# A change to a kernel

A Trainium2 kernel in raw Bass. Each change is traced through the code before it is run; then its result is given, and at the end why.

## The inputs

From the reference program:

~~~python
kernel_name = 'mk_xattn_seq_d4_seqx_r4_e2b37e'
~~~

The reference program's inputs, by name, type and shape:

~~~text
x: float32 [2, 1024, 256]
ctx_1024: float32 [2, 77, 256]
itok_BxS_0_255: int32 [2, 1024]
mask_Bx1x1xS2_if1: int32 [2, 1, 1, 77]
L0_xattn_w_qkv: float32 [256, 768]
L0_xattn_b_qkv: float32 [768]
L0_xattn_w_ckv: float32 [256, 512]
L0_xattn_b_ckv: float32 [512]
L0_xattn_g1: float32 [256]
L0_xattn_be1: float32 [256]
L0_xattn_g2: float32 [256]
L0_xattn_be2: float32 [256]
L0_xattn_gf: float32 [256]
L0_xattn_bf: float32 [256]
L0_xattn_w1: float32 [256, 1024]
L0_xattn_b1: float32 [1024]
L0_xattn_w2: float32 [1024, 256]
L0_xattn_b2: float32 [256]
L1_xattn_Wq: float32 [3, 256, 256]
L1_xattn_bq: float32 [3, 256]
L1_xattn_Wk: float32 [3, 256, 256]
L1_xattn_bk: float32 [3, 256]
L1_xattn_Wv: float32 [3, 256, 256]
L1_xattn_bv: float32 [3, 256]
L1_xattn_gamma: float32 [3, 256]
L1_xattn_beta: float32 [3, 256]
L1_xattn_Wff: float32 [3, 256, 256]
L1_xattn_bff: float32 [3, 256]
L2_xattn_gamma_q: float32 [256]
L2_xattn_gamma_kv: float32 [256]
L2_xattn_Wq: float32 [256, 256]
L2_xattn_Wk: float32 [256, 256]
L2_xattn_Wv: float32 [256, 256]
L2_xattn_Wo: float32 [256, 256]
L3_xattn_wv: float32 [16, 16]
L3_xattn_wk: float32 [16, 16]
L3_xattn_wq: float32 [16, 16]
L3_xattn_w_out: float32 [256, 256]
L3_xattn_b_out: float32 [256]
L3_xattn_g1: float32 [256]
L3_xattn_beta1: float32 [256]
L3_xattn_w_ff1: float32 [256, 1024]
L3_xattn_b_ff1: float32 [1024]
L3_xattn_w_ff2: float32 [1024, 256]
L3_xattn_b_ff2: float32 [256]
L3_xattn_g2: float32 [256]
L3_xattn_beta2: float32 [256]
~~~

## The kernel

This version passes the check below. Parts that the changes do not touch are left out, as marked.

~~~python
from contextlib import ExitStack
import concourse.bass as bass
from concourse import mybir
F32 = mybir.dt.float32
F32R = mybir.dt.float32r
BF16 = mybir.dt.bfloat16
I32 = mybir.dt.int32
ALU = mybir.AluOpType
ACT = mybir.ActivationFunctionType
AX = mybir.AxisListType
ds = bass.ds
B, T, D, F, SC = 2, 1024, 256, 1024, 77
P = 128
TOK = B * T
NT = TOK // P
TB = T // P
CH = 512
NC = TOK // CH
KT = D // P
ROWS_L0 = ["bv", "bcv", "b2", "g2", "be2"]
ROWS_L1 = ["bv0", "bv1", "bv2", "gamma0", "gamma1", "gamma2", "beta0", "beta1", "beta2", "bff0", "bff1", "bff2"]
ROWS_L3 = ["bout", "g1", "beta1", "bff2", "g2", "beta2"]
COLS = {"L0q": 0, "L0k": 2, "L0c": 4, "L0f": 6, "L1q": 14, "L1k": 20, "L3f": 26, "g1": 34, "be1": 36,
        "gf": 38, "bf": 40, "gamma": 42, "beta": 48, "gq": 54, "L3g1": 56, "L3beta1": 58}
NCOLS = 60
# ... lines 26 to 30 left out
K_RUNS = [(0, 3), (1, 3), (2, 3)]
K16 = 96
M_ROWS = 3
# ... lines 34 to 41 left out
        self.step, self.var_ready, self.std_ready, self.scale_ready, self.normed, self.weighted, self.finished = s
class TurnSems:
    def __init__(self, s):
        self.turned, self.taken = s
class SquareSems:
    def __init__(self, s):
        self.product2, self.taken2 = s
class FeedForwardSems:
    def __init__(self, s):
        self.hid_product, self.hid_ready, self.hid_high, self.hid_split, self.hid_used, self.added, \
# ... lines 52 to 58 stand in the diff
        self.stored, self.v_stored, self.first_part = s[7:11], s[11:15], s[15]
class AttentionSems:
# ... lines 61 to 65 left out
class WindowSems:
    def __init__(self, s):
        (self.ctx_moments, self.ctx_rooted, self.ctx_scaled, self.ctx_turned, self.ctx_taken, self.kv_product,
         self.kv_copied, self.kv_split, self.moments, self.rooted, self.scaled, self.turned, self.taken, self.q_product,
         self.q_taken, self.k_gathered, self.k_used, self.v_gathered, self.v_taken, self.weighed, self.summed,
         self.o_turned, self.o_taken, self.o_product, self.added) = s
class HotSems:
    def __init__(self, s):
# ... lines 74 to 80 stand in the diff
         self.v_ready, self.encoded, self.keyed, self.diagonal, self.scored, self.centred, self.raised, self.summed,
         self.weighed, self.p_turned, self.p_taken, self.valued, self.added) = s[0:20]
# ... lines 83 to 85 left out
        self.mms, self.n, self.func, self.bias, self.reverse, self.dst = mms, n, func, bias, reverse, dst
class ValueItem:
    def __init__(self, mms, p, row, g, dst):
        self.mms, self.p, self.row, self.g, self.dst = mms, p, row, g, dst
# ... lines 90 to 92 left out
        self.first, self.last, self.index = first, last, index
# ... lines 94 to 96 left out
        self.window, self.scale, self.masked, self.query_mask = window, scale, masked, query_mask
# ... lines 98 to 106 left out
def program(nc, ctx, a, out):
    def sb(name, shape, dt=F32):
        return ctx.enter_context(nc.sbuf_tensor(name, shape, dt))
    def lasting(prefix, n):
        return [ctx.enter_context(nc.semaphore(f"{prefix}_{i}")) for i in range(n)]
    sets = [[ctx.enter_context(nc.semaphore(f"set{r}_{i}")) for i in range(SEMAPHORES)] for r in range(3)]
    taken = {}
    def sems(stage, kind, count):
        n = taken.get(stage, 0)
        taken[stage] = n + count
        assert taken[stage] <= SEMAPHORES
        return kind(sets[stage % 3][n:n + count])
    def dram(name, shape, dt):
        return nc.dram_tensor(name, shape, dt, kind="Internal").ap()
    X = sb("x_res", [P, NT, D])
    Y = sb("y_tok", [P, NT * D])
    XT = sb("x_feat", [P, NT * D])
    WA = sb("w_even", [P, 6656])
    WB = sb("w_odd", [P, 4096])
    RA = sb("rows_even", [P, len(ROWS_L3) + 1, D])
    RB = sb("rows_odd", [P, len(ROWS_L1), D])
    STK = sb("stacks", [P, 2, 8192], F32R)
    VS = sb("v_group", [P, 2, 1152])
    OT = sb("o_feat", [P, CH])
    OD = sb("o_denom", [64, CH])
    SCR = sb("scratch", [P, CH])
    MB = sb("mask_rows", [P, TOK], BF16)
    COL = sb("cols", [P, NCOLS])
    CTXN = sb("ctx_tok", [P, B, D])
    CTXT = sb("ctx_feat", [P, KT, B * SC])
    ID = sb("ident", [P, P])
# ... lines 138 to 142 left out
    ONES_ROW = sb("ones_row", [1, P])
# ... lines 144 to 147 left out
    RS = sb("rstd", [P, NT])
    NB = sb("minus_mean_rstd", [P, NT])
# ... lines 150 to 152 left out
    MP = sb("neg_max_parts", [32, 3, 3, P], BF16)
    MPR = sb("neg_max_parts_r", [16, 3, 2, P], F32R)
# ... lines 155 to 157 left out
    KB = sb("key_bias", [P, NT])
    QM = sb("query_mask", [P, NT])
# ... lines 160 to 164 left out
    PS = ctx.enter_context(nc.psum_tensor("banks", [P, 8, CH], F32))
    X2 = X[:, :, :].rearrange("p t d -> p (t d)")
    Y3 = Y[:, :].rearrange("p (t d) -> p t d", d=D)
    XTF = XT[:, :].rearrange("p (k n) -> p k n", k=KT)
    PSUMS = XT[:, :].rearrange("p (c r h n) -> p c r h n", c=2, r=2, h=2)[:, :, 1]
    PB = XT[:, :].rearrange("p (s r h n) -> p s r h n", s=2, r=2, h=2)
# ... lines 171 to 179 left out
    def next_stage(e, who):
# ... lines 181 to 183 left out
        if who == "gpsimd":
            for sem in sets[(stages[who] - 1) % 3][0:taken.get(stages[who] - 1, 0)]:
                e.sem_clear(sem)
    def need(e, sem, value):
        if not (isinstance(value, int) and value <= 0):
            e.wait_ge(sem, value)
# ... lines 190 to 195 left out
    W3 = Weights(w1=wview(WA, 0, KT, F), w2=wview(WA, 2048, F // P, D), out=wview(WA, 4096, KT, D),
                         bd=[WA[:, 4608 + 128 * j:4608 + 128 * (j + 1)] for j in range(5)])
    def row(R, names, name):
        return R[:, names.index(name), :]
# ... lines 200 to 260 left out
    def ln(stage):
        return sems(stage, NormSems, 7)
    def four(src3, c, p=P):
        return src3[0:p, 4 * c:4 * c + 4, :]
    def wide(r):
        return r.unsqueeze(1).broadcast_to([P, 4, D])
    def ln_steps(e, s, src, mode, eps, add=None, weighted=None, arrived=None):
        def statistics(c):
            if arrived is not None:
                e.wait_ge(arrived[c], 16)
            if add is not None:
                e.tensor_tensor(four(src, c), four(src, c), four(add, c), ALU.add)
                e.drain()
            for t in range(4 * c, 4 * c + 4):
                e.bn_stats(STATS[:, t, :], src[:, t, :])
            e.drain()
            for t in range(4 * c, 4 * c + 4):
                e.bn_aggr(MV[:, t, :], STATS[:, t, :])
            e.drain()
            v = slice(4 * c, 4 * c + 4)
            mean, var = MV[:, v, 0], MV[:, v, 1]
            if mode == "rms":
                e.tensor_tensor(VE[:, v], mean, mean, ALU.mult)
                e.drain()
                e.scalar_tensor_tensor(VE[:, v], VE[:, v], eps, var, ALU.add, ALU.add).then_inc(s.var_ready, 1)
            elif mode == "unbiased":
                e.tensor_scalar(VE[:, v], var, D / (D - 1.0), None, ALU.mult).then_inc(s.var_ready, 1)
            else:
                e.tensor_scalar(VE[:, v], var, eps, None, ALU.add).then_inc(s.var_ready, 1)
        def scales(c):
            v = slice(4 * c, 4 * c + 4)
            e.wait_ge(s.std_ready, c + 1)
            if mode == "unbiased":
                e.tensor_scalar(SD[:, v], SD[:, v], eps, None, ALU.add)
                e.drain()
            if mode == "rms":
                e.reciprocal(RS[:, v], SD[:, v]).then_inc(s.scale_ready, 1)
                return
            e.reciprocal(RS[:, v], SD[:, v])
            e.drain()
            e.scalar_tensor_tensor(NB[:, v], MV[:, v, 0], -1.0, RS[:, v], ALU.mult, ALU.mult).then_inc(s.scale_ready, 1)
        def add_bias(c):
            e.wait_ge(s.weighted, c + 1)
            e.tensor_tensor(four(weighted[0], c), four(weighted[0], c), wide(weighted[1]), ALU.add).then_inc(s.finished, 1)
        return statistics, scales, add_bias
    def ln_vector(e, s, src, mode, eps, add=None, weighted=None, arrived=None):
        statistics, scales, add_bias = ln_steps(e, s, src, mode, eps, add, weighted, arrived)
        for c in range(NC + 1):
            if c < NC:
                statistics(c)
            if c > 0:
                scales(c - 1)
            if weighted and c > 2:
                add_bias(c - 3)
        if weighted:
            for c in range(NC - 2, NC):
                add_bias(c)
    def ln_gpsimd(e, s, z, g, dst):
        for c in range(NC):
            e.wait_ge(s.normed, c + 1)
            e.tensor_tensor(four(dst, c), four(z, c), wide(g), ALU.mult).then_inc(s.weighted, 1)
    def square_root(e, s, c):
        v = slice(4 * c, 4 * c + 4)
        e.wait_ge(s.var_ready, c + 1)
        e.activation(SD[:, v], VE[:, v], ACT.Sqrt).then_inc(s.std_ready, 1)
    def normalise(e, s, c, src, dst, mode):
        e.wait_ge(s.scale_ready, c + 1)
        for t in range(4 * c, 4 * c + 4):
            z = e.activation(dst[:, t, :], src[:, t, :], ACT.Identity, scale=RS[:, t:t + 1],
                             bias=0.0 if mode == "rms" else NB[:, t:t + 1])
        z.then_inc(s.normed, 1)
    def ln_scalar(e, s, src, dst, mode, tn=None, cols=None):
        for c in range(NC + 2):
            if c < NC:
                square_root(e, s, c)
            if 0 < c <= NC:
                normalise(e, s, c - 1, src, dst, mode)
            if tn is not None and c > 1:
                take_turned(e, tn, c - 2, cols)
    def turn_chunk(e, s, c, src, ready=None):
# ... lines 341 to 348 left out
    def take_turned(e, s, c, cols=None):
# ... lines 350 to 356 left out
    def turn_tensor(e, s, src, ready=None):
        for c in range(NC):
            turn_chunk(e, s, c, src, ready)
    def turn_scalar(e, s, cols=None):
        for c in range(NC):
            take_turned(e, s, c, cols)
    def turn_square_tensor(e, tn, sq, w, src, ready=None):
        for c in range(NC + 1):
            if c < NC:
                turn_chunk(e, tn, c, src, ready)
            if c > 0:
                e.wait_ge(tn.taken, 2 * c)
                square_tensor(e, sq, w, range(2 * c - 2, 2 * c))
    def tokens(src3):
        return lambda t, k: src3[:, t, k * P:(k + 1) * P]
    def turn_ctx_tensor(e, s, src, ready=None, value=1):
# ... lines 373 to 387 left out
    VT = [SCR[:, :], OT[:, :], VS[:, 1, P:P + CH], VS[:, 1, P + CH:P + 2 * CH]]
# ... lines 389 to 392 left out
        nf = nv = 0
# ... lines 394 to 425 left out
        def step(ins):
            nonlocal steps
            ins.then_inc(s.step, 1)
            steps += 1
            e.wait_ge(s.step, steps)
# ... lines 431 to 474 left out
        nf = nv = 0
# ... lines 476 to 502 left out
    def project(stage):
        return sems(stage, ProjectSems, 16)
    def q_items(b, w, off, dst, bias, func, diag=False):
        its = []
        for half in range(T // CH):
# ... lines 508 to 517 left out
    def c_items(w, off, dst, bias, func, diag=False):
# ... lines 519 to 541 left out
    def vc_items(w, off, rowv, dst, ngroup, diag=False):
# ... lines 543 to 552 left out
    def attention(stage, dh, groups, ctx_keys=False, self_keys=False, causal=False, window=False, scale=1.0,
                  masked=False, query_mask=False, constants_kept=False):
# ... lines 555 to 560 left out
        A.turn = 3
# ... lines 562 to 625 left out
        turn = sum(count(k + 1) for k in range(A.turn)) if A.loop else 0
# ... lines 627 to 925 left out
    def attention_scalar(e, A):
        s = A.s
        def run(i, r):
# ... lines 929 to 931 left out
            for t in A.tiles:
                for pair in range(A.pairs):
# ... lines 934 to 939 left out
                    if A.window:
                        e.activation(dst, dst, ACT.Square, scale=A.scale).then_inc(s.p_ready, 1)
                    else:
# ... lines 943 to 947 left out
                        e.activation(dst, PS[:, 2 * (st % 2):2 * (st % 2) + 2, 0:CH - t.q0], ACT.Exp, scale=A.scale,
                                     bias=bias).then_inc(s.p_ready, 1)
        each_step(A, e, run)
    def attention_vector(e, A):
# ... lines 952 to 956 left out
        def gate(t, r, g):
# ... lines 958 to 961 left out
            e.scalar_tensor_tensor(PB[:, t.index % 2, r, :, :], PS[:, 2 * (st % 2):2 * (st % 2) + 2, :], 0.0, win,
                                   ALU.max, ALU.mult).then_inc(s.gated, 1)
        def part_of_max(i, n, bank, g):
            kind, h, qt, half = A.chunks[i]
# ... lines 966 to 968 left out
            if kind == "ctx":
                src = PS[:, bank, 0:qt * 80].rearrange("p (j n) -> p j n", j=qt)[:, :, 0:SC]
                if A.masked and A.dh == 64:
# ... lines 972 to 975 left out
                    src = tmp
                e.tensor_reduce(maxf[:, h:h + qt, 2], src, AX.X, ALU.max).then_inc(s.chunk_free, 1)
            elif A.masked:
                qt, half = qt[0]
                k0 = g // (A.n // B) * T + half * CH
                e.tensor_tensor_reduce(scratch, PS[:, bank, :], MB[:, k0:k0 + CH], 1.0, LOWEST, ALU.add, ALU.max,
                                       maxp[:, h, qt, half:half + 1]).then_inc(s.chunk_free, 1)
            else:
                at = 0
                for qt, half in qt:
                    wide = min(CH, (qt + 1) * P - half * CH)
# ... lines 987 to 993 left out
        def split_max(v, bank):
# ... lines 995 to 998 left out
            e.tensor_scalar(mt, PS[0:w, bank, 0:P], -1.0, None, ALU.mult).then_inc(s.chunk_free, 1)
            e.drain()
            if A.dh == 16:
                p2, p3 = (MP[0:w, v, k, :] for k in (1, 2))
# ... lines 1003 to 1006 left out
                e.tensor_tensor(p3, mt, p2, ALU.subtract).then_inc(s.max_split, 1)
            else:
                e.tensor_tensor(MPR[0:w, v, 1, :], mt, p1.bitcast(F32), ALU.subtract).then_inc(s.max_split, 1)
# ... lines 1010 to 1021 left out
        def output(w, n, bank, g, c):
# ... lines 1023 to 1032 left out
            dst = Y[:, :].rearrange("p (b c j g w) -> p b c j g w", b=B, c=2, j=4, g=per)[
                :, ds(b, 1), c, :, ds(g % per, 1), :].rearrange("p o j q (h w) -> p (o j q) h w", h=A.nh)
            rc = RC[:, 0:4 * A.nh].rearrange("p (j h) -> p j h", j=4).unsqueeze(3).broadcast_to([P, 4, A.nh, A.dh])
            e.tensor_tensor(dst, o[:, :, :, 0:A.dh], rc, ALU.mult).then_inc(s.chunk_free, 1)
        def run(i, r):
            g = i * A.turn + r
            for idx, items in enumerate(numbered(A, i, r)):
# ... lines 1040 to 1042 left out
                for w, dg, k, n, bank in items:
                    if w == "C":
                        last = A.nt0 if k == 0 else A.nt
                        e.wait_ge(s.pv_tile, (g + dg) * A.nt + last)
# ... lines 1047 to 1050 left out
                        e.tensor_copy(OT[:, :], PS[:, 4 + k if A.dh == 16 else 4, :]).then_inc(s.copied, 1)
# ... lines 1052 to 1060 left out
    HID = [SCR[:, :], OT[:, :]]
    W_H, W_L = (STK1[:, 4096 * i:4096 * (i + 1)] for i in range(2))
# ... lines 1063 to 1078 stand in the diff
        if c < NC:
# ... lines 1080 to 1102 stand in the diff
                o = PS[:, 4 + 2 * (c % 2) + t // 2, t % 2 * D:(t % 2 + 1) * D]
                ts = slice(t * P, (t + 1) * P)
                for h, w in ((HID_H, w2h), (HID_H, w2l), (HID_L, w2h)):
                    mm = e.matmul(o, h[:, i % 4, ts], w[:, m, :], start=m == 0 and t % 2 == 0 and h is HID_H and w is w2h,
                                  stop=m == MT_F - 1 and h is HID_L, skip_group_check=True)
            mm.then_inc(s.hid_used, 1)
        n = NC * MT_F
# ... lines 1110 to 1171 stand in the diff
            for t in range(2):
                for k in range(KT):
                    tt = 2 * j + t
# ... lines 1175 to 1197 stand in the diff
    REP = WF[:, 640:640 + KT * B * NK].rearrange("p (k b n) -> p k b n", k=KT, b=B)
# ... lines 1199 to 1205 stand in the diff
    DK = WA[:, 6272:6528].bitcast(BF16).rearrange("p (j n) -> p j n", j=4)
    LPART = [STK1[:, at:at + 1024].rearrange("p (k n) -> p k n", k=2) for at in (8192, 9216, 12288, 13312)]
# ... lines 1208 to 1215 left out
    def context_tensor(e, s):
        e.wait_ge(ld.w1a, 80)
        for m in range(KT):
            for k in range(KT):
                mm = e.matmul(PS[:, m, 0:B * SC], W1[0]["k"][:, k, m * P:(m + 1) * P], CTXT[:, k, :],
                              start=k == 0, stop=k == KT - 1)
        mm.then_inc(s.key_product, 1)
        ones, bias = ONES_ROW[0:1, 0:KROWS], row(RB, ROWS_L1, "bv0")
# ... lines 1224 to 1246 stand in the diff
        own, other = (VB[0:KROWS, :, :, 64 * i:64 * (i + 1)] for i in range(2))
        gap = KROWS - SC
        e.affine_select(out=own, in_=own, compare_op=ALU.is_ge, fill=0.0, base=SC - 1,
                        pattern=[[0, B], [-gap, 3], [0, 64]], channel_multiplier=-1)
        e.affine_select(out=other, in_=other, compare_op=ALU.is_ge, fill=0.0, base=-SC,
                        pattern=[[0, B], [gap, 3], [0, 64]], channel_multiplier=1)
    def zeros_vector(e, s):
        e.tensor_reduce(KC[0:SC, :], CTXN[0:SC, :, :], AX.X, ALU.add)
        e.drain()
        e.tensor_scalar(KZ[0:SC, 0:B], KC[0:SC, :], 0.0, None, ALU.is_equal).then_inc(s.zeros_found, 1)
    def zeros_gpsimd(e, s):
        e.wait_ge(s.zeros_found, 1)
        for b in range(B):
            e.tensor_scalar(DM[0:SC, b, :].rearrange("p (h n) -> p h n", h=4),
                            IDB[0:SC, 0:SC].unsqueeze(1).broadcast_to([SC, 4, SC]), KZ[0:SC, b:b + 1], NEG1 * 8,
                            ALU.mult, ALU.mult)
    def layer_numbers(front):
        turns, features, values = {}, {}, {}
        def add(table, key, use=True):
# ... lines 1266 to 1290 left out
    def layer_tensor(e, s, nm, l, front, items):
        turns, features, values = layer_numbers(front)
        depth = 1 if front else 4
        def turn(kind, c, src):
            for k in range(KT):
                n = turns[kind, c, k]
                need(e, s.taken, n - 1)
                for j in range(4):
                    m = e.transpose(PS[:, 2 + n % 2, j * P:(j + 1) * P], src[:, 4 * c + j, k * P:(k + 1) * P], ID[:, :])
                m.then_inc(s.turned, 1)
        def turn_mask(c):
# ... lines 1302 to 1304 left out
            for j in range(4):
                m = e.matmul(PS[:, 2 + n % 2, j * P:(j + 1) * P], ONEB[:, :], DK[:, j, :], start=True, stop=True,
                             skip_group_check=True)
            m.then_inc(s.turned, 1)
        def feature(kind, c, j, mms, ready):
            n = features[kind, c, j]
            e.wait_ge(s.taken, turns[ready, c, KT - 1] + 1)
# ... lines 1312 to 1318 left out
        def projected(c, j):
            feature("f", c, j, items.features[c][j].mms, "enc")
        def value(c, j):
            n = values["v", c, j]
            e.wait_ge(s.taken, turns["enc", c, KT - 1] + 1)
# ... lines 1324 to 1328 left out
        def forward(c, p):
            n = values["ff", c, p]
            e.wait_ge(s.taken, turns["y", c, KT - 1] + 1)
# ... lines 1332 to 1338 left out
        def scores(t):
# ... lines 1340 to 1344 left out
            for m in range(KT):
                mm = e.matmul(PS[:, 5, 2 * SC * m:2 * SC * (m + 1)], QT[:, c % 2, m, j * P:(j + 1) * P],
                              KBD[:, m, b, :], start=False, stop=True, skip_group_check=True)
            mm.then_inc(s.scored, 1)
# ... lines 1349 to 1401 left out
        def take(kind, c, cols=None):
# ... lines 1403 to 1471 left out
        statistics, scales, add_bias = ln_steps(e, nm, X, "unbiased", 1e-8, add=None if front else Y3,
                                                weighted=(X, row(RB, ROWS_L1, f"beta{l}")))
# ... lines 1474 to 1670 left out
        def turn(u):
            need(e, s.taken, u)
            for i in range(2):
                for k in range(KT):
                    m = e.transpose(PS[:, 4, k * D + i * P:k * D + (i + 1) * P], X[:, 2 * u + i, k * P:(k + 1) * P], ID[:, :])
            m.then_inc(s.turned, 1)
# ... lines 1677 to 1703 left out
        def project_out(u):
            e.wait_ge(s.o_taken, u + 1)
            need(e, s.added, u)
            for i in range(2):
                for k in range(KT):
                    m = e.matmul(PS[:, 7, i * D:(i + 1) * D], OU[:, u % 2, k, i * P:(i + 1) * P], W2["o"][:, k, :],
                                 start=k == 0, stop=k == KT - 1, skip_group_check=True)
            m.then_inc(s.o_product, 1)
# ... lines 1712 to 1798 left out
    def window_vector(e, s):
# ... lines 1800 to 1812 left out
        def scale(c):
# ... lines 1814 to 1823 left out
        def weigh(u):
# ... lines 1825 to 1835 left out
            e.tensor_tensor(WN[:, u % 2].rearrange("p (t j h) -> p t j h", t=2, j=NEAR), w,
                            DEN.unsqueeze(2).broadcast_to([P, 2, NEAR, 16]), ALU.mult).then_inc(s.weighed, 1)
        def add(u):
            e.wait_ge(s.o_product, u + 1)
            x = X[:, 2 * u:2 * u + 2, :]
            e.tensor_tensor(x, x, PS[:, 7, :].rearrange("p (t n) -> p t n", t=2), ALU.add).then_inc(s.added, 1)
# ... lines 1842 to 1853 left out
        e.tensor_tensor(KV_L[0:SC], KV_F[0:SC], KV_H[0:SC].bitcast(F32), ALU.subtract).then_inc(s.kv_split, 1)
# ... lines 1855 to 1877 left out
            e.drain()
            e.tensor_tensor(o, o, v[:, 2, :], ALU.add).then_inc(s.summed, 1)
# ... lines 1880 to 1903 stand in the diff
    sections0 = [(q_items(b, W0.qkv, 0, q3_dst, COLS["L0q"], ID_F) + q_items(b, W0.qkv, D, k3_dst, COLS["L0k"], ID_F),
                  v_items(b, W0.qkv, 2 * D, bv0, V16, 4, 1)) for b in range(B)]
    sections0[0] = (c_items(W0.ckv, 0, c3_dst, COLS["L0c"], ID_F) + sections0[0][0],
# ... lines 1907 to 1920 left out
    r3 = lambda n: RA[:, ROWS_L3.index(n), :]
    gkv = RA[:, len(ROWS_L3), :]
    col = lambda scale, bias, l=0: (COLS[scale] + 2 * l, None if bias is None else COLS[bias] + 2 * l)
    block = ctx.enter_context(nc.Block())
    @block.sync
    def _(e):
        nxt = lambda: next_stage(e, "sync")
# ... lines 1928 to 1932 left out
        project_sync(e, p0, sections0, 3, False, at0)
        nxt()
        attention_sync(e, at0)
# ... lines 1936 to 1942 stand in the diff
        nxt()
        attention_sync(e, at1[1])
# ... lines 1945 to 1957 left out
        nxt()
        nxt()
# ... lines 1960 to 1967 stand in the diff
            e.wait_ge(ln3o.finished, c + 1)
            e.dma_start(o[:, 4 * c:4 * c + 4, :], X[:, 4 * c:4 * c + 4, :]).then_inc(ld.out, 16)
        e.wait_ge(ld.out, 16 * NC)
    @block.gpsimd
    def _(e):
        nxt = lambda: next_stage(e, "gpsimd")
        load_pool(e)
        nxt()
        nxt()
        clear_slots(e, at0)
# ... lines 1978 to 1988 stand in the diff
        e.memset(WA[:, 4608:4992], 0.0).then_inc(ld.cleared, 1)
        attention_gpsimd(e, at1[1])
# ... lines 1991 to 1998 left out
        window_gpsimd(e, wd)
        nxt()
        nxt()
# ... lines 2002 to 2012 stand in the diff
        nxt()
        turn_ctx_tensor(e, tn0c, CTXN)
        turn_tensor(e, tn0, tokens(Y3), ln0.normed)
        nxt()
        project_tensor(e, p0, sections0)
# ... lines 2018 to 2027 stand in the diff
        attention_tensor(e, at1[1])
        nxt()
        layer_tensor(e, ly[1], ln1[1], 1, False, items1[1])
# ... lines 2031 to 2037 left out
        turn_tensor(e, tn3, tokens(X))
        nxt()
        project_tensor(e, p3, sections3)
# ... lines 2041 to 2051 stand in the diff
        nxt()
        turn_ctx_scalar(e, tn0c)
        ln_scalar(e, ln0, X, Y3, "layer", tn0, col("g1", "be1"))
        nxt()
        project_scalar(e, p0, sections0, 3)
# ... lines 2057 to 2068 stand in the diff
        attention_scalar(e, at1[1])
        nxt()
        layer_scalar(e, ly[1], ln1[1], 1, False)
# ... lines 2072 to 2079 left out
        turn_scalar(e, tn3)
        nxt()
        project_scalar(e, p3, sections3, 3)
# ... lines 2083 to 2094 stand in the diff
        nxt()
        ln_vector(e, ln0, X, "layer", 1e-5, arrived=ld.x_chunks)
        nxt()
        project_vector(e, p0, sections0, 3, False)
# ... lines 2099 to 2110 stand in the diff
        attention_vector(e, at1[1])
        nxt()
        layer_vector(e, ly[1], ln1[1], 1, False, items1[1])
# ... lines 2114 to 2118 left out
        square_vector(e, sq1, leaky=row(RB, ROWS_L1, "bff2"))
# ... lines 2120 to 2124 left out
        nxt()
        project_vector(e, p3, sections3, 3, False)
# ... lines 2127 to 2137 stand in the diff
    from concourse.bass_utils import run_bass_kernel_spmd
    g = {k: np.asarray(v) for k, v in inputs.items()}
    l0, l1, l2, l3 = (lambda n, p=f"L{i}_xattn_": g[p + n] for i in range(4))
    cols = lambda v: v.reshape(-1, P).T
# ... lines 2142 to 2171 left out
~~~

## The check

Each version is built for the chip and then run in the instruction-level simulator with its race detector on. The run must end, and the outputs must be finite and agree with the reference within bounds. A version can fail by a data race, a semaphore race, a deadlock, NaN or inf, wrong values, a read of memory that it has not written, or a refusal by the build. The simulator fills memory that was never written with NaN and refuses most reads of bytes that still belong to an earlier tile. The race detector takes semaphore waits and drains, with what follows from them, as order. Queue order serves between TensorE's matmuls and transposes, except in the row-tile case below; on another engine it does not order a compute instruction's write after an earlier compute instruction's read, whatever the distance. It also counts as data races, when nothing orders them, two engines on one PSUM bank and 32-partition quadrant, reads included; two matmuls from different row tiles of one tiling mode into one bank and quadrant; and two Pool instructions in which different Q7 cores both read or both write the same 16 partitions, the cores being counted from each operand's start partition. A wait on an engine's compute instruction covers its earlier compute instructions. Most reads of SBUF or PSUM bytes last written under another tensor's name are refused, padding included.

## Change 1, to the kernel above

~~~diff
--- before.py
+++ after.py
@@ -52,7 +52,7 @@
             self.x_high, self.x_split = s
 class SplitSems:
     def __init__(self, s):
-        self.w_high, = s
+        self.w_high, self.w_low = s
 class ProjectSems:
     def __init__(self, s):
         self.product, self.evacuated, self.split, self.step, self.v_product, self.v_taken, self.v_ready = s[0:7]
@@ -74,7 +74,7 @@
         self.squared, = s
 class ContextSems:
     def __init__(self, s):
-        self.key_product, self.value_product, self.values_ready, self.zeros_found = s
+        self.key_product, self.keys_ready, self.value_product, self.values_ready, self.zeros_found = s
 class LayerSems:
     def __init__(self, s):
         (self.turned, self.taken, self.f_product, self.f_taken, self.split, self.v_product, self.v_taken,
@@ -1063,16 +1063,20 @@
     XH, XL = (STK1[:, 8192 + 2048 * i:8192 + 2048 * (i + 1)].rearrange("p (s k n) -> p s k n", s=2, k=KT) for i in range(2))
     HID_H, HID_L = (STK1[:, 12288 + 2048 * i:12288 + 2048 * (i + 1)].rearrange("p (s n) -> p s n", s=4) for i in range(2))
     MT_F = F // P
-    def split_weights_scalar(e, s, w):
-        for i in range(8):
+    def split_high(e, s, w, half):
+        for i in range(4 * half, 4 * half + 4):
             a = slice(CH * i, CH * (i + 1))
             h = e.activation(W_H[:, a], w[:, a], ACT.Copy)
         h.then_inc(s.w_high, 1)
-    def split_weights_gpsimd(e, s, w):
-        e.wait_ge(s.w_high, 1)
-        e.tensor_tensor(W_L, w, W_H.bitcast(F32), ALU.subtract)
-    def split_tokens_scalar(e, s, c):
+    def split_low(e, s, w, half):
+        e.wait_ge(s.w_high, half + 1)
+        for i in range(4 * half, 4 * half + 4):
+            a = slice(CH * i, CH * (i + 1))
+            h = e.tensor_tensor(W_L[:, a], w[:, a], W_H[:, a].bitcast(F32), ALU.subtract)
+        h.then_inc(s.w_low, 1)
+    def split_tokens_scalar(e, s, tn, c):
         if c < NC:
+            e.wait_ge(tn.taken, KT * (c + 1))
             need(e, s.hid_product, (c - 1) * MT_F)
             e.activation(XH[:, c % 2], XTF[:, :, c * CH:(c + 1) * CH], ACT.Copy).then_inc(s.x_high, 1)
     def split_tokens_vector(e, s, c):
@@ -1080,23 +1084,27 @@
             e.wait_ge(s.x_high, c + 1)
             e.tensor_tensor(XL[:, c % 2], XTF[:, :, c * CH:(c + 1) * CH], XH[:, c % 2].bitcast(F32), ALU.subtract)\
                 .then_inc(s.x_split, 1)
-    def ffn_tensor(e, s):
+    def ffn_tensor(e, s, sp, between):
         w1h, w1l = (w[:, 0:2048].rearrange("p (k n) -> p k n", k=KT) for w in (W_H, W_L))
         w2h, w2l = (w[:, 2048:4096].rearrange("p (m n) -> p m n", m=MT_F) for w in (W_H, W_L))
         def hidden(i):
             c, m = divmod(i, MT_F)
-            need(e, s.hid_high, i - 3)
+            need(e, s.hid_high, i - 2)
+            if i == 0:
+                e.wait_ge(sp.w_low, 1)
             if m == 0:
                 e.wait_ge(s.x_split, c + 1)
             ms = slice(m * P, (m + 1) * P)
             for k in range(KT):
                 for w, x in ((w1h, XH), (w1h, XL), (w1l, XH)):
-                    mm = e.matmul(PS[:, i % 4, :], w[:, k, ms], x[:, c % 2, k, :],
+                    mm = e.matmul(PS[:, i % 3, :], w[:, k, ms], x[:, c % 2, k, :],
                                   start=k == 0 and w is w1h and x is XH, stop=k == KT - 1 and w is w1l)
             mm.then_inc(s.hid_product, 1)
         def second(i):
             c, m = divmod(i, MT_F)
             e.wait_ge(s.hid_split, i + 1)
+            if i == 0:
+                e.wait_ge(sp.w_low, 2)
             if m == 0:
                 need(e, s.added, 2 * (c - 1))
             for t in range(4):
@@ -1110,62 +1118,262 @@
         for i in range(n + 3):
             if i < n:
                 hidden(i)
+                between(*divmod(i, MT_F))
             if i >= 3:
                 second(i - 3)
-    def ffn_scalar(e, s, func, col, last=None):
-        split_tokens_scalar(e, s, 0)
+    def ffn_scalar(e, s, func, col, between):
         for i in range(NC * MT_F):
-            if i % MT_F == 2:
-                split_tokens_scalar(e, s, i // MT_F + 1)
             e.wait_ge(s.hid_product, i + 1)
             need(e, s.hid_split, i - 1)
             m = i % MT_F
             bias = COL[:, col + m:col + m + 1]
-            e.activation(HID[i % 2], PS[:, i % 4, :], func, bias=bias).then_inc(s.hid_ready, 1)
+            e.activation(HID[i % 2], PS[:, i % 3, :], func, bias=bias).then_inc(s.hid_ready, 1)
             need(e, s.hid_used, i - 3)
-            e.activation(HID_H[:, i % 4, :], PS[:, i % 4, :], func, bias=bias).then_inc(s.hid_high, 1)
-            if last is not None and i > MT_F:
-                if m == 5:
-                    square_root(e, last, i // MT_F - 1)
-                if m == 6:
-                    normalise(e, last, i // MT_F - 1, X, Y3, "layer")
-        if last is not None:
-            square_root(e, last, NC - 1)
-            normalise(e, last, NC - 1, X, Y3, "layer")
-    def add_row(e, r):
-        e.tensor_tensor(X[:, :, :], X[:, :, :], r.unsqueeze(1).broadcast_to([P, NT, D]), ALU.add)
-        e.drain()
-    def ffn_vector(e, s, b2, last=None):
-        if last is not None:
-            statistics, scales, add_bias = ln_steps(e, last, X, "layer", 1e-5, weighted=(X, r3("beta2")))
-        split_tokens_vector(e, s, 0)
-        add_row(e, b2)
-        def add_sums(c):
-            e.wait_ge(s.hid_used, (c + 1) * MT_F)
-            for k in range(2):
-                x = X[:, 4 * c + 2 * k:4 * c + 2 * k + 2, :]
-                e.tensor_tensor(x, x, PS[:, 4 + 2 * (c % 2) + k, :].rearrange("p (t d) -> p t d", t=2), ALU.add)\
-                    .then_inc(s.added, 1)
+            e.activation(HID_H[:, i % 4, :], PS[:, i % 3, :], func, bias=bias).then_inc(s.hid_high, 1)
+            between(*divmod(i, MT_F))
+    def ffn_vector(e, s, between):
         for i in range(NC * MT_F):
-            if i % MT_F == 2:
-                split_tokens_vector(e, s, i // MT_F + 1)
             e.wait_ge(s.hid_high, i + 1)
             e.tensor_tensor(HID_L[:, i % 4, :], HID[i % 2], HID_H[:, i % 4, :].bitcast(F32), ALU.subtract)\
                 .then_inc(s.hid_split, 1)
-            if i % MT_F == 4 and i > MT_F:
-                add_sums(i // MT_F - 1)
-                if last is not None:
-                    e.drain()
-                    statistics(i // MT_F - 1)
-            if last is not None and i > MT_F and i % MT_F == 5:
-                scales(i // MT_F - 1)
-            if last is not None and i > MT_F and i % MT_F == 7:
-                add_bias(i // MT_F - 1)
-        add_sums(NC - 1)
-        if last is not None:
-            e.drain()
-            for step in (statistics, scales, add_bias):
-                step(NC - 1)
+            between(*divmod(i, MT_F))
+    def add_sums(e, s, c):
+        e.wait_ge(s.hid_used, (c + 1) * MT_F)
+        for k in range(2):
+            x = X[:, 4 * c + 2 * k:4 * c + 2 * k + 2, :]
+            e.tensor_tensor(x, x, PS[:, 4 + 2 * (c % 2) + k, :].rearrange("p (t d) -> p t d", t=2), ALU.add)\
+                .then_inc(s.added, 1)
+    def add_row_to(e, c, r):
+        e.tensor_tensor(four(X, c), four(X, c), wide(r), ALU.add)
+    def turn_alone(e, s, c, ks, src):
+        for k in ks:
+            need(e, s.taken, 2 * c + k)
+            for j in range(4):
+                t = e.transpose(PS[:, 3, j * P:(j + 1) * P], src[:, 4 * c + j, k * P:(k + 1) * P], ID[:, :])
+            t.then_inc(s.turned, 1)
+    BOTH = range(KT)
+    def take_alone(e, s, c, ks, cols):
+        for k in ks:
+            e.wait_ge(s.turned, 2 * c + k + 1)
+            scale, bias = cols or (None, None)
+            e.activation(XTF[:, k, c * CH:(c + 1) * CH], PS[:, 3, :], ACT.Identity,
+                         scale=1.0 if scale is None else COL[:, scale + k:scale + k + 1],
+                         bias=0.0 if bias is None else COL[:, bias + k:bias + k + 1]).then_inc(s.taken, 1)
+    def gain_gpsimd(e, s, c, g, dst):
+        e.wait_ge(s.normed, c + 1)
+        e.tensor_tensor(four(dst, c), four(Y3, c), wide(g), ALU.mult).then_inc(s.weighted, 1)
+    def first_ffn_tensor(e, s, sp, cs, nf, tn):
+        context_tensor(e, cs)
+        e.wait_ge(nf.normed, 1)
+        turn_alone(e, tn, 0, BOTH, Y3)
+        e.wait_ge(cs.keys_ready, 1)
+        e.wait_ge(cs.values_ready, B)
+        def between(c, m):
+            if m in (4, 5) and c + 1 < NC:
+                e.wait_ge(nf.normed, c + 2)
+                turn_alone(e, tn, c + 1, (m - 4,), Y3)
+        ffn_tensor(e, s, sp, between)
+    def first_ffn_scalar(e, s, sp, cs, n2, nf, tn):
+        cols = (COLS["gf"], COLS["bf"])
+        split_high(e, sp, W0_FF, 0)
+        square_root(e, n2, 0)
+        normalise(e, n2, 0, X, Y3, "layer")
+        split_high(e, sp, W0_FF, 1)
+        context_keys_scalar(e, cs)
+        square_root(e, n2, 1)
+        square_root(e, nf, 0)
+        normalise(e, nf, 0, Y3, Y3, "layer")
+        normalise(e, n2, 1, X, Y3, "layer")
+        context_values_scalar(e, cs)
+        take_alone(e, tn, 0, BOTH, cols)
+        split_tokens_scalar(e, s, tn, 0)
+        def between(c, m):
+            if m == 1 and c + 2 < NC:
+                square_root(e, n2, c + 2)
+            if m == 2 and c + 1 < NC:
+                square_root(e, nf, c + 1)
+            if m == 3 and c + 1 < NC:
+                normalise(e, nf, c + 1, Y3, Y3, "layer")
+            if m == 4 and c + 2 < NC:
+                normalise(e, n2, c + 2, X, Y3, "layer")
+            if m in (5, 6) and c + 1 < NC:
+                take_alone(e, tn, c + 1, (m - 5,), cols)
+            if m == 6 and c + 1 < NC:
+                split_tokens_scalar(e, s, tn, c + 1)
+        ffn_scalar(e, s, ACT.Gelu, COLS["L0f"], between)
+    def first_ffn_vector(e, s, zs, n2, nf):
+        statistics, scales, add_bias = ln_steps(e, n2, X, "layer", 1e-5, add=Y3, weighted=(Y3, row(RA, ROWS_L0, "be2")))
+        statistics_f, scales_f, _ = ln_steps(e, nf, Y3, "layer", 1e-5)
+        b2 = row(RA, ROWS_L0, "b2")
+        def second_norm(c):
+            add_bias(c)
+            e.drain()
+            statistics_f(c)
+        statistics(0)
+        scales(0)
+        statistics(1)
+        second_norm(0)
+        scales(1)
+        scales_f(0)
+        add_row_to(e, 0, b2)
+        split_tokens_vector(e, s, 0)
+        def between(c, m):
+            if m == 0 and c + 2 < NC:
+                statistics(c + 2)
+            if m == 1 and c + 1 < NC:
+                second_norm(c + 1)
+            if m == 2 and c + 1 < NC:
+                scales_f(c + 1)
+            if m == 3 and c + 2 < NC:
+                scales(c + 2)
+            if m == 4 and c > 0:
+                add_sums(e, s, c - 1)
+            if m == 5 and c + 1 < NC:
+                add_row_to(e, c + 1, b2)
+            if m == 6 and c + 1 < NC:
+                split_tokens_vector(e, s, c + 1)
+            if m == 7 and c == 0:
+                zeros_vector(e, zs)
+        ffn_vector(e, s, between)
+        add_sums(e, s, NC - 1)
+    def first_ffn_gpsimd(e, sp, cs, zs, n2):
+        g2 = row(RA, ROWS_L0, "g2")
+        split_low(e, sp, W0_FF, 0)
+        for c in range(NC):
+            gain_gpsimd(e, n2, c, g2, Y3)
+            if c == 0:
+                split_low(e, sp, W0_FF, 1)
+            if c == 1:
+                context_gpsimd(e, cs)
+        zeros_gpsimd(e, zs)
+    def last_ffn_tensor(e, s, sp, to, sq, nm, tz):
+        def free(turned_out, projected, turned_z):
+            need(e, to.taken, turned_out)
+            need(e, sq.taken2, projected)
+            need(e, tz.taken, turned_z)
+        def turn(ts, c, ks, counts):
+            for k in ks:
+                free(counts[0] + (k if ts is to else 0), counts[1], counts[2] + (k if ts is tz else 0))
+                for j in range(4):
+                    t = e.transpose(PS[:, 3, j * P:(j + 1) * P], Y3[:, 4 * c + j, k * P:(k + 1) * P], ID[:, :])
+                t.then_inc(ts.turned, 1)
+        def turn_out(c, ks, turned_z):
+            turn(to, c, ks, (2 * c, 2 * c, turned_z))
+        def turn_z(c, ks, turned_out):
+            e.wait_ge(nm.normed, c + 1)
+            turn(tz, c, ks, (turned_out, turned_out, 2 * c))
+        def project_out(c, p, turned_z):
+            free(2 * c + 2, 2 * c + p, turned_z)
+            for i in range(2):
+                t = 4 * c + 2 * p + i
+                for k in range(KT):
+                    m = e.matmul(PS[:, 3, i * D:(i + 1) * D], XTF[:, k, t * P:(t + 1) * P], W3.out[:, k, :],
+                                 start=k == 0, stop=k == KT - 1, skip_group_check=True)
+            m.then_inc(sq.product2, 1)
+        for c in range(2):
+            turn_out(c, BOTH, 0)
+            project_out(c, 0, 0)
+            project_out(c, 1, 0)
+        turn_z(0, BOTH, 4)
+        def between(c, m):
+            if m in (0, 1) and c + 2 < NC:
+                turn_out(c + 2, (m,), 2 * c + 2)
+            if m in (3, 4) and c + 2 < NC:
+                project_out(c + 2, m - 3, 2 * c + 2)
+            if m in (5, 6) and c + 1 < NC:
+                turn_z(c + 1, (m - 5,), 2 * min(c + 3, NC))
+        ffn_tensor(e, s, sp, between)
+    def last_ffn_scalar(e, s, sp, to, nm, tz, last):
+        cols = (COLS["L3g1"], COLS["L3beta1"])
+        split_high(e, sp, W3_FF, 0)
+        take_alone(e, to, 0, BOTH, None)
+        split_high(e, sp, W3_FF, 1)
+        square_root(e, nm, 0)
+        take_alone(e, to, 1, BOTH, None)
+        normalise(e, nm, 0, X, Y3, "layer")
+        take_alone(e, tz, 0, BOTH, cols)
+        split_tokens_scalar(e, s, tz, 0)
+        def between(c, m):
+            if m in (1, 2) and c + 2 < NC:
+                take_alone(e, to, c + 2, (m - 1,), None)
+            if m == 1 and c + 1 < NC:
+                square_root(e, nm, c + 1)
+            if m == 3 and c + 1 < NC:
+                normalise(e, nm, c + 1, X, Y3, "layer")
+            if m == 4 and c > 0:
+                square_root(e, last, c - 1)
+            if m in (6, 7) and c + 1 < NC:
+                take_alone(e, tz, c + 1, (m - 6,), cols)
+            if m == 7 and c + 1 < NC:
+                split_tokens_scalar(e, s, tz, c + 1)
+            if m == 5 and c > 0:
+                normalise(e, last, c - 1, X, Y3, "layer")
+        ffn_scalar(e, s, ACT.Relu, COLS["L3f"], between)
+        square_root(e, last, NC - 1)
+        normalise(e, last, NC - 1, X, Y3, "layer")
+    def last_ffn_vector(e, s, sq, nm, last):
+        statistics, scales, add_bias = ln_steps(e, nm, X, "layer", 1e-5, weighted=(X, r3("beta1")))
+        statistics_o, scales_o, add_bias_o = ln_steps(e, last, X, "layer", 1e-5, weighted=(X, r3("beta2")))
+        def add_projected(c, p):
+            n = 2 * c + p
+            e.wait_ge(sq.product2, n + 1)
+            x = X[:, 2 * n:2 * n + 2, :]
+            e.tensor_tensor(x, x, PS[:, 3, :].rearrange("p (t d) -> p t d", t=2), ALU.add).then_inc(sq.taken2, 1)
+        def attention_added(c):
+            for p in range(2):
+                add_projected(c, p)
+            e.drain()
+        def rows_added(c):
+            add_bias(c)
+            e.drain()
+            add_row_to(e, c, r3("bff2"))
+        for c in range(2):
+            add_row_to(e, c, r3("bout"))
+        e.drain()
+        attention_added(0)
+        statistics(0)
+        scales(0)
+        attention_added(1)
+        for c in range(2, NC):
+            add_row_to(e, c, r3("bout"))
+        rows_added(0)
+        split_tokens_vector(e, s, 0)
+        def between(c, m):
+            if m == 0 and c + 1 < NC:
+                statistics(c + 1)
+            if m == 1 and c + 1 < NC:
+                scales(c + 1)
+            if m in (3, 4) and c + 2 < NC:
+                add_projected(c + 2, m - 3)
+            if m == 4 and c > 0:
+                add_sums(e, s, c - 1)
+                e.drain()
+                statistics_o(c - 1)
+            if m == 5 and c + 1 < NC:
+                rows_added(c + 1)
+            if m == 4 and c > 0:
+                scales_o(c - 1)
+            if m == 7 and c + 1 < NC:
+                split_tokens_vector(e, s, c + 1)
+            if m == 0 and c > 1:
+                add_bias_o(c - 2)
+        ffn_vector(e, s, between)
+        add_bias_o(NC - 2)
+        add_sums(e, s, NC - 1)
+        e.drain()
+        statistics_o(NC - 1)
+        scales_o(NC - 1)
+        add_bias_o(NC - 1)
+    def last_ffn_gpsimd(e, sp, nm, last):
+        split_low(e, sp, W3_FF, 0)
+        split_low(e, sp, W3_FF, 1)
+        gain_gpsimd(e, nm, 0, r3("g1"), X)
+        for c in range(NC):
+            if c + 1 < NC:
+                gain_gpsimd(e, nm, c + 1, r3("g1"), X)
+            if c > 0:
+                gain_gpsimd(e, last, c - 1, r3("g2"), X)
+        gain_gpsimd(e, last, NC - 1, r3("g2"), X)
     def square_tensor(e, s, w, pairs_of_tiles):
         for j in pairs_of_tiles:
             need(e, s.taken2, j - 3)
@@ -1175,23 +1383,18 @@
                     m = e.matmul(PS[:, j % 4, t * D:(t + 1) * D], XTF[:, k, tt * P:(tt + 1) * P], w[:, k, :],
                                  start=k == 0, stop=k == KT - 1, skip_group_check=True)
             m.then_inc(s.product2, 1)
-    def square_vector(e, s, bias=None, leaky=None):
-        if bias is not None:
-            add_row(e, bias)
+    def square_vector(e, s, leaky):
         for j in range(NT // 2):
             e.wait_ge(s.product2, j + 1)
             o = PS[:, j % 4, :].rearrange("p (t d) -> p t d", t=2)
             x = X[:, 2 * j:2 * j + 2, :]
-            if leaky is None:
-                e.tensor_tensor(x, x, o, ALU.add).then_inc(s.taken2, 1)
-            else:
-                y = SCR[:, :].rearrange("p (t d) -> p t d", t=2)
-                z = OT[:, :].rearrange("p (t d) -> p t d", t=2)
-                e.tensor_tensor(y, o, leaky.unsqueeze(1).broadcast_to([P, 2, D]), ALU.add).then_inc(s.taken2, 1)
-                e.drain()
-                e.scalar_tensor_tensor(z, y, 0.2, y, ALU.mult, ALU.max)
-                e.drain()
-                e.tensor_tensor(x, x, z, ALU.add)
+            y = SCR[:, :].rearrange("p (t d) -> p t d", t=2)
+            z = OT[:, :].rearrange("p (t d) -> p t d", t=2)
+            e.tensor_tensor(y, o, leaky.unsqueeze(1).broadcast_to([P, 2, D]), ALU.add).then_inc(s.taken2, 1)
+            e.drain()
+            e.scalar_tensor_tensor(z, y, 0.2, y, ALU.mult, ALU.max)
+            e.drain()
+            e.tensor_tensor(x, x, z, ALU.add)
     WF = WA
     KBD = WF[:, 0:616].rearrange("p (m b n) -> p m b n", m=KT, b=B)
     NK = 4 * SC + 1
@@ -1199,7 +1402,7 @@
     VB = WF[:, 640:640 + 768].rearrange("p (b j n) -> p b j n", b=B, j=3)
     PTURN = WF[:, 1408:1408 + 768].rearrange("p (s j n) -> p s j n", s=2, j=3)
     QT = WF[:, 2560:2560 + 2048].rearrange("p (s m n) -> p s m n", s=2, m=KT)
-    DM = WF[:, 4608:4608 + 308].bitcast(BF16).rearrange("p (b n) -> p b n", b=B)
+    DM = MB[:, 1424:1424 + 616].rearrange("p (b n) -> p b n", b=B)
     PROB = [SCR[:, 0:NK], OT[:, 0:NK]]
     KROWS = 103
     LBUF = WA[:, 5248:6272].rearrange("p (s n) -> p s n", s=2)
@@ -1224,23 +1427,25 @@
         for b in range(B):
             for j in range(3):
                 cols = slice(64 * j, 64 * j + P)
-                o = PS[0:KROWS, 2 + b, j * P:(j + 1) * P]
+                o = PS[0:KROWS, 4 + b, j * P:(j + 1) * P]
                 for k in range(KT):
                     e.matmul(o, REP[:, k, b, KROWS * j:KROWS * (j + 1)], W1[0]["v"][:, k, cols], start=k == 0, stop=False,
                              skip_group_check=True)
                 mm = e.matmul(o, ones, bias[0:1, cols], start=False, stop=True, skip_group_check=True)
         mm.then_inc(s.value_product, 1)
-    def context_scalar(e, s):
+    def context_keys_scalar(e, s):
         e.wait_ge(s.key_product, 1)
         for m in range(KT):
             for h in range(2):
                 rows = slice(64 * h, 64 * h + 64)
                 at = COLS["L1k"] + m
-                e.activation(KBD[rows, m, :, SC * h:SC * (h + 1)], PS[rows, m, 0:B * SC].rearrange("p (b n) -> p b n", b=B),
-                             ACT.Relu, bias=COL[rows, at:at + 1])
+                last = e.activation(KBD[rows, m, :, SC * h:SC * (h + 1)],
+                                    PS[rows, m, 0:B * SC].rearrange("p (b n) -> p b n", b=B), ACT.Relu, bias=COL[rows, at:at + 1])
+        last.then_inc(s.keys_ready, 1)
+    def context_values_scalar(e, s):
         e.wait_ge(s.value_product, 1)
         for b in range(B):
-            e.activation(VB[0:KROWS, b], PS[0:KROWS, 2 + b, 0:3 * P].rearrange("p (j n) -> p j n", j=3), ACT.Relu)\
+            e.activation(VB[0:KROWS, b], PS[0:KROWS, 4 + b, 0:3 * P].rearrange("p (j n) -> p j n", j=3), ACT.Relu)\
                 .then_inc(s.values_ready, 1)
     def context_gpsimd(e, s):
         e.wait_ge(s.values_ready, B)
@@ -1880,24 +2085,23 @@
     turn = lambda n: sems(n, TurnSems, 2)
     sq = lambda n: sems(n, SquareSems, 2)
     ff = lambda n: sems(n, FeedForwardSems, 8)
-    at1 = [None] + [attention(5 + 2 * l, 64, 4, self_keys=True, scale=0.125, masked=True, query_mask=True,
+    at1 = [None] + [attention(4 + 2 * l, 64, 4, self_keys=True, scale=0.125, masked=True, query_mask=True,
                               constants_kept=l == 2) for l in (1, 2)]
-    ly = [sems(6 + 2 * l, LayerSems, 28) for l in (0, 1)]
+    ly = [sems(5 + 2 * l, LayerSems, 28) for l in (0, 1)]
     at0 = attention(3, 16, 8, ctx_keys=True, self_keys=True, causal=True, scale=0.25)
-    at3 = attention(14, 16, 8, ctx_keys=True, scale=0.0625, masked=True)
-    p0, p3 = project(2), project(13)
-    wd, hot = sems(11, WindowSems, 25), sems(10, HotSems, 1)
-    cx = sems(4, ContextSems, 4)
-    zr = sems(5, ContextSems, 4)
+    at3 = attention(13, 16, 8, ctx_keys=True, scale=0.0625, masked=True)
+    p0, p3 = project(2), project(12)
+    wd, hot = sems(10, WindowSems, 25), sems(9, HotSems, 1)
+    cx = sems(4, ContextSems, 5)
     ln0, ln02, ln0f = ln(1), ln(4), ln(4)
-    ln1 = [ln(6), ln(8), ln(10)]
-    ln3, ln3o = ln(16), ln(17)
+    ln1 = [ln(5), ln(7), ln(9)]
+    ln3, ln3o = ln(14), ln(14)
     tn0, tn0c, tn0f = turn(1), turn(1), turn(4)
-    tn1f, sq1 = turn(10), sq(10)
-    tn3, tn3o, tn3f = turn(12), turn(15), turn(16)
-    sq3 = sq(15)
-    ff0, ff3 = ff(5), ff(17)
-    sp0, sp3 = sems(4, SplitSems, 1), sems(16, SplitSems, 1)
+    tn1f, sq1 = turn(9), sq(9)
+    tn3, tn3o, tn3f = turn(11), turn(14), turn(14)
+    sq3 = sq(14)
+    ff0, ff3 = ff(4), ff(14)
+    sp0, sp3 = sems(4, SplitSems, 2), sems(14, SplitSems, 2)
     W0_FF, W3_FF = WA[:, 2560:6656], WA[:, 0:4096]
     ID_F, RELU = ACT.Identity, ACT.Relu
     bv0, bcv0 = row(RA, ROWS_L0, "bv"), row(RA, ROWS_L0, "bcv")
@@ -1936,7 +2140,6 @@
         e.wait_ge(ld.w1c, 32)
         nxt()
         load_layer(e, 1, ld.w1b)
-        nxt()
         e.wait_ge(ld.w1b, 64)
         nxt()
         layer_sync(e, ly[0], items1[0], at1[1])
@@ -1960,8 +2163,6 @@
         project_sync(e, p3, sections3, 3, False, at3)
         nxt()
         attention_sync(e, at3)
-        nxt()
-        nxt()
         nxt()
         o = out.rearrange("b (t p) d -> p (b t) d", p=P)
         for c in range(NC):
@@ -1978,11 +2179,7 @@
         nxt()
         context_prepare_gpsimd(e)
         nxt()
-        ln_gpsimd(e, ln02, Y3, row(RA, ROWS_L0, "g2"), Y3)
-        split_weights_gpsimd(e, sp0, W0_FF)
-        context_gpsimd(e, cx)
-        nxt()
-        zeros_gpsimd(e, zr)
+        first_ffn_gpsimd(e, sp0, cx, cx, ln02)
         nxt()
         layer_gpsimd(e, ly[0], ln1[0], 0, True, at1[1])
         nxt()
@@ -2002,11 +2199,7 @@
         clear_slots(e, at3)
         nxt()
         nxt()
-        nxt()
-        split_weights_gpsimd(e, sp3, W3_FF)
-        ln_gpsimd(e, ln3, Y3, r3("g1"), X)
-        nxt()
-        ln_gpsimd(e, ln3o, Y3, r3("g2"), X)
+        last_ffn_gpsimd(e, sp3, ln3, ln3o)
     @block.tensor
     def _(e):
         nxt = lambda: next_stage(e, "tensor")
@@ -2018,10 +2211,7 @@
         nxt()
         attention_tensor(e, at0)
         nxt()
-        context_tensor(e, cx)
-        turn_tensor(e, tn0f, tokens(Y3), ln0f.normed)
-        nxt()
-        ffn_tensor(e, ff0)
+        first_ffn_tensor(e, ff0, sp0, cx, ln0f, tn0f)
         nxt()
         layer_tensor(e, ly[0], ln1[0], 0, True, items1[0])
         nxt()
@@ -2041,11 +2231,7 @@
         nxt()
         attention_tensor(e, at3)
         nxt()
-        turn_square_tensor(e, tn3o, sq3, W3.out, tokens(Y3))
-        nxt()
-        turn_tensor(e, tn3f, tokens(Y3), ln3.normed)
-        nxt()
-        ffn_tensor(e, ff3)
+        last_ffn_tensor(e, ff3, sp3, tn3o, sq3, ln3, tn3f)
     @block.scalar
     def _(e):
         nxt = lambda: next_stage(e, "scalar")
@@ -2057,12 +2243,7 @@
         nxt()
         attention_scalar(e, at0)
         nxt()
-        split_weights_scalar(e, sp0, W0_FF)
-        ln_scalar(e, ln02, X, Y3, "layer")
-        context_scalar(e, cx)
-        ln_scalar(e, ln0f, Y3, Y3, "layer", tn0f, col("gf", "bf"))
-        nxt()
-        ffn_scalar(e, ff0, ACT.Gelu, COLS["L0f"])
+        first_ffn_scalar(e, ff0, sp0, cx, ln02, ln0f, tn0f)
         nxt()
         layer_scalar(e, ly[0], ln1[0], 0, True)
         nxt()
@@ -2083,12 +2264,7 @@
         nxt()
         attention_scalar(e, at3)
         nxt()
-        turn_scalar(e, tn3o)
-        nxt()
-        split_weights_scalar(e, sp3, W3_FF)
-        ln_scalar(e, ln3, X, Y3, "layer", tn3f, col("L3g1", "L3beta1"))
-        nxt()
-        ffn_scalar(e, ff3, ACT.Relu, COLS["L3f"], ln3o)
+        last_ffn_scalar(e, ff3, sp3, tn3o, ln3, tn3f, ln3o)
     @block.vector
     def _(e):
         nxt = lambda: next_stage(e, "vector")
@@ -2099,12 +2275,7 @@
         nxt()
         attention_vector(e, at0)
         nxt()
-        ln_vector(e, ln02, X, "layer", 1e-5, add=Y3, weighted=(Y3, row(RA, ROWS_L0, "be2")))
-        e.drain()
-        ln_vector(e, ln0f, Y3, "layer", 1e-5)
-        nxt()
-        zeros_vector(e, zr)
-        ffn_vector(e, ff0, row(RA, ROWS_L0, "b2"))
+        first_ffn_vector(e, ff0, cx, ln02, ln0f)
         nxt()
         layer_vector(e, ly[0], ln1[0], 0, True, items1[0])
         nxt()
@@ -2127,11 +2298,7 @@
         nxt()
         attention_vector(e, at3)
         nxt()
-        square_vector(e, sq3, bias=r3("bout"))
-        nxt()
-        ln_vector(e, ln3, X, "layer", 1e-5, weighted=(X, r3("beta1")))
-        nxt()
-        ffn_vector(e, ff3, r3("bff2"), ln3o)
+        last_ffn_vector(e, ff3, sq3, ln3, ln3o)
 def kernel(**inputs):
     import numpy as np
     import concourse.bacc as bacc
~~~

### Trace

1. The diff in order.
   - SplitSems gains `w_low`, ContextSems gains `keys_ready`.
   - Weight splitting is halved (STK columns 0:8192). `split_tokens_scalar` waits on `tn.taken`.
   - `hidden` rotates over banks 0 to 2 and waits `hid_high` at i-2. Gates on `w_low` are added.
   - New `between` hooks carry norms, turns, projections and adds, through bank 3.
   - `first_ffn_*` merges old stages 4 and 5; `last_ffn_*` merges 15, 16 and 17.
   - `square_vector` keeps only the leaky form.
   - DM moves from WA to MB[:, 1424:2040]; context values move to banks 4 and 5.
   - Stages are renumbered and `nxt()` calls removed.

2. Stage numbering. Before, the late stages were at3=14, then 15, 16, 17; now at3=13 and then 14. Each engine loses one early `nxt()` and two late ones. On sync, "load_layer(e, 1, ld.w1b)" stays in stage 4 and the w1b wait moves there, before the `nxt()` into 5. Totals: stage 4 holds 5+7+7+2+8+2=31, stage 14 holds 7+7+2+2+2+8+2=30, and stage 5 holds 28+7=35, as old stage 6 did. The limit is not exceeded.

3. Does the three-bank rotation overwrite an unread bank? hidden(3) writes bank 0 after `hid_high` 1, which is the second scalar read of i=0. hidden(31) writes bank 1 after 29, which covers i=28. Scalar reads both times before that increment. HID_H slot i%4 waits `hid_used` i-3, covering i-4; HID[i%2] waits `hid_split` i-1, covering i-2. Closed.

4. Could that rotation stall? Tensor iteration i has already issued second(i-4), giving `hid_used` i-3, exactly what scalar needs at i. The `between` waits sit ahead of second(i-3), so scalar can still reach index i.

5. Weights. Half 0 is columns 0:2048, w1; half 1 is w2. `hidden(0)` waits `w_low` 1 and `second(0)` waits 2. Pool waited `w_high` for each half, so the high parts are ordered too.

6. Prologue of the first FFN. Scalar needs n2 statistics(0), scales(0), then `key_product`, statistics(1), then nf's var_ready 1. The last comes from `second_norm(0)`, which waits `weighted` 1; Pool gives it after split_low(0) and `normed` 1. Vector `scales(1)` needs sqrt(n2,1), issued before sqrt(nf,0), so no cycle forms. Pool's context wait on `values_ready` 2 comes after gain 1, and scalar issues normalise(n2,1) before the values.

7. Context banks. Keys are read from banks 0 and 1; tensor waits `keys_ready` 1 before hidden(0). Values are in 4 and 5; it waits `values_ready` 2 before second(0). Bank 3 alone takes the turns. Bank conflicts close.

8. Middle trip c=1 of the first FFN. Vector: m0 statistics(3), m1 second_norm(2), m2 scales_f(2), m3 scales(3). Scalar: m1 sqrt(n2,3), m2 sqrt(nf,2), m3 normalise(nf,2), m4 normalise(n2,3). Each wait meets a producer at the same or a lower index. Tensor m4 waits nf.normed 3, from scalar m3. At m5 it waits taken 5, from scalar's m5, which needs `hid_product` 14, already issued. Scalar m6 splits chunk 2 after `hid_product` 8, so XH slot 0 is free.

9. Do the two norms collide on MV, VE, SD, RS and NB? They use the same chunk slices. statistics_f(c) follows `weighted` c+1, which follows `normed` and therefore scale_ready and every earlier read. X chunk c+1 gets b2 at m5, after second_norm(c+1) at m1, hence after the scalar read of X. Closed.

10. Same-engine order on vector. add_row_to(c+1) at m5 precedes add_sums(c+1) by more than one chunk. The `hid_high` wait at index i implies scalar waited `hid_split` i-1, covering vector through the HID_L subtract of i-2. That chain is semaphore order, so nothing rests on queue distance.

11. Last FFN, bank 3. Prologue `free` values (to, projected, z): turn_out(0) (0,0,0),(1,0,0); project (2,0,0),(2,1,0); turn_out(1) (2,2,0),(3,2,0); project (4,2,0),(4,3,0); turn_z(0) (4,4,0),(4,4,1). Trip c=0: (4,4,2),(5,4,2),(6,4,2),(6,5,2),(6,6,2),(6,6,3). Trip c=1 reaches turn_z(2) with (8,8,4); c=2 has turn_z(3) with (8,8,6). Each write waits for exactly every earlier reader.

12. Is Y3 or XTF overwritten early? normalise(nm,c) follows product2 of chunk c through taken2 and statistics, so turn_out(c) has read Y3. turn_z follows `normed`, so XTF chunk c has been read by project_out before tz overwrites it. normalise(last,c) follows rows_added(c), hence Pool's gain. It also follows `hid_used` of chunk c, hence its turns.

13. Last FFN waits. Pool order is nm0, nm1, nm2, last0, nm3, last1, last2, last3. Vector (1,5) needs nm2, before last0. Vector (2,0) needs last0, normalised at scalar (1,5). Vector (2,5) needs nm3, after last0. At (c,4) scales_o needs sqrt(last,c-1) from scalar (c,4), whose var_ready came just before. Chunk 2 of X is projected at (0,3),(0,4) and read at (1,0); the chain of step 10 covers it. Store waits `finished` 1 to 4, and vector emits add_bias_o 0, 1, 2, 3.

14. DM. Columns 1424:2040 of bf16 MB fit in 2048, and [2, 308] matches 4*77. Zeros are found at (0,7) and Pool writes after that wait; WA is no longer written there, which avoids overlap with W_L's source in WA. The first read is in stage 5, after the stage step. Does stage 5 write mask columns there while scores still read DM? `turn_mask` exists in `layer_tensor`, but its place in the schedule and its reader are left out. The question cannot be settled from printed lines.

15. Operands. Pool touches only STK, WA, X, Y3 and MB, no PSUM, which the Trainium skill's PSUM page forbids to it. All new Pool operands start at partition 0. Fp32 transposes and scalar reads of bank 3 are legal.

16. Weighing. No certain fault appears. The riskiest new access is tensor's repeated write of bank 3 between two readers; the three waits of `free` close it. The leftover risk is MB's reuse for DM, with its readers and the mask writer unprinted. The forecast is a pass.

Verdict before the run: it passes the check (chance of passing: 71 in 100).

### Result

The version passed the check.

## Why change 1 passed

A near version failed with a data race:

~~~text
RaceCondition: Single-core race (core 0)
READ(x_feat) without proper synchronization with prior op WRITE(x_feat) which is Activation instruction #320, but this READ is only synchronized with Activation instructions through #319.
Prior Instruction I-10852 : ACT Activation wait:S[set1_19]>=2 out=[dt.float32@x_feat_set+2048:[[4096, 128], [1, 512]]] in=[dt.float32@banks_set+1536:[[4096, 128], [1, 512]], dt.float32@cols_set+41:[[60, 128], [1, 1]], dt.float32@cols_set+39:[[60, 128], [1, 1]], 0] func=ActivationFunctionType.Identity  update:S[set1_20]++1
[cut]
~~~

From that version to this one (the hunks that bear on the fault; 7 others are left out):

~~~diff
--- before.py
+++ after.py
@@ -1075,6 +1075,7 @@
             h = e.tensor_tensor(W_L[:, a], w[:, a], W_H[:, a].bitcast(F32), ALU.subtract)
         h.then_inc(s.w_low, 1)
-    def split_tokens_scalar(e, s, c):
+    def split_tokens_scalar(e, s, tn, c):
         if c < NC:
+            e.wait_ge(tn.taken, KT * (c + 1))
             need(e, s.hid_product, (c - 1) * MT_F)
             e.activation(XH[:, c % 2], XTF[:, :, c * CH:(c + 1) * CH], ACT.Copy).then_inc(s.x_high, 1)
@@ -1184,6 +1186,6 @@
         normalise(e, n2, 1, X, Y3, "layer")
         context_values_scalar(e, cs)
-        take_alone(e, tn, 0, cols)
-        split_tokens_scalar(e, s, 0)
+        take_alone(e, tn, 0, BOTH, cols)
+        split_tokens_scalar(e, s, tn, 0)
         def between(c, m):
             if m == 1 and c + 2 < NC:
~~~

The easiest place to break is the scalar engine's own hand-over of XTF. `take_alone` writes `XTF[:, k, c * CH:(c + 1) * CH]`, and `split_tokens_scalar` reads the same chunk for XH on the same engine, straight afterwards in the prologue.

The line that keeps it right is `e.wait_ge(tn.taken, KT * (c + 1))`. For chunk 0 it waits for 2, the increment on the k=1 take. For chunk 3 it waits for 8. The last FFN passes `tz`, whose takes fill XTF there.

The near version called `split_tokens_scalar(e, s, 0)` without that wait. Its message fits: the unordered write is at `x_feat_set+2048`, which is k=1 of chunk 0. Its column operands are 39 and 41, which are `gf`+1 and `bf`+1. It waits `set1_19` >= 2 and increments `set1_20`, which are stage 4's `turned` and `taken`. The missing Activation #320 is this write. The reader is not printed; likely it is the XH copy.

The deciding rule comes from the check text and the message: only waits and drains order accesses outside TensorE. The Trainium skill's VectorE page measured stale same-engine reads, including a ScalarE accumulator result used as the next `scale`; this exact pair on a chip is not run.

The vector split is covered through `x_high`. Bank 3 is kept in order by `need(e, s.taken, 2 * c + k)` and by `free`.

The trace in hindsight. The forecast was right, but no step tested the access that the near version broke. Step 1 only lists the `tn.taken` wait. Step 8 checks "XH slot 0 is free", not whether XTF has landed. Step 16 ranks bank 3 riskiest; its closure by `free` is sound for the last FFN.

Step 15 is false: "Pool touches only STK, WA, X, Y3 and MB". Pool also reads the RA rows `g2` and `g1`, and `zeros_gpsimd` reads IDB and KZ.

The recounted semaphore totals 31, 30 and 35, the `free` triples and the rotation waits are right.

Step 14 rested on left-out lines about the mask writer and the DM readers. The pass settles that doubt for the simulator only.

To carry over. When a change puts a producer and its consumer next to each other on ScalarE, check that a semaphore wait covers the last producing write before the read, or that an explicit drain stands between them, even though both are on one queue.
